# A change to a kernel

A Trainium2 kernel in raw Bass. Each change is traced through the code before it is run; then its result is given, and at the end why.

## The inputs

The reference program's inputs, by name, type and shape:

~~~text
L0_attn_a_x: float32 [16, 256, 128]
L0_attn_a_w_qkv: float32 [384, 128]
L0_attn_a_b_qkv: float32 [384]
L0_attn_a_w_out: float32 [128, 128]
L0_attn_a_b_out: float32 [128]
L0_attn_a_omega: float32 [2, 16, 8, 32]
L0_attn_a_quad_nodes: float32 [2]
L0_attn_a_quad_weights: float32 [2]
L0_attn_b_ln_g: float32 [128]
L0_attn_b_ln_b: float32 [128]
L0_attn_b_in_proj_w: float32 [512, 128]
L0_attn_b_conv_w: float32 [256, 1, 4]
L0_attn_b_conv_b: float32 [256]
L0_attn_b_x_proj_w: float32 [40, 256]
L0_attn_b_dt_proj_w: float32 [256, 8]
L0_attn_b_dt_proj_b: float32 [256]
L0_attn_b_A_log: float32 [256, 16]
L0_attn_b_D: float32 [256]
L0_attn_b_out_proj_w: float32 [128, 256]
L0_attn_b_glu_w: float32 [256, 128]
L0_attn_b_glu_b: float32 [256]
L0_ffn_w_gate: float32 [352, 128]
L0_ffn_w_up: float32 [352, 128]
L0_ffn_w_down: float32 [128, 352]
~~~

## The kernel

This version passes the check below. Parts that the changes do not touch are left out, as marked.

~~~python
from contextlib import ExitStack
import concourse.bass as bass
from concourse import mybir
ALU = mybir.AluOpType
ACT = mybir.ActivationFunctionType
AXIS = mybir.AxisListType
F32 = mybir.dt.float32
BF16 = mybir.dt.bfloat16
U32 = mybir.dt.uint32
P = 128
C = 128
BATCH, SEQ = 16, 256
SEQS = 2
TILES = SEQS * SEQ // P
TOK = SEQS * SEQ
# ... lines 16 to 18 left out
PAIRS = HEADS // 2
# ... lines 20 to 23 left out
CHUNKS = SEQ // P
HID = 352
FP4_BLOCK = 16
HCH = [(0, 128), (128, 128), (256, 96)]
INNER, STATES, TAPS, RANK = 256, 16, 4, 8
DT = INNER // P
SLOTS = SEQS * PAIRS
PARTS = 3
BC = 2 * STATES
LN_EPS = 1e-5
EXP_LOW, EXP_HIGH = 2.0611536224385579e-09, 4.8516519540979028e+08
EXPONENT = 0x7F800000
# ... lines 36 to 42 stand in the diff
        self.register, self.offset = register, offset
    def times(self, factor, plus):
        constant = self.offset * factor + plus
        return constant if self.register is None else self.register * factor + constant
class Turn:
    def __init__(self, register, i):
        offset = 0 if register is not None else i
        self.new, self.mid, self.old = [Group(register, offset - k) for k in range(3)]
        self.is_first = i == 0
        self.is_draining = i == GROUPS
        self.is_last = i == GROUPS + 1
        self.has_ffn_b = 2 <= i < GROUPS
        self.has_new = i < GROUPS
        self.has_mid = 1 <= i <= GROUPS
        self.has_old = i >= 2
class Events:
    def __init__(self, sem, per_group, unit):
        self.sem, self.per_group, self.unit = sem, per_group, unit
    def at(self, group, n):
        return group.times(self.per_group * self.unit, (2 * self.per_group + n) * self.unit)
def build(nc, x_in, w_qkv_t, b_qkv, w_out_t, b_out, omega_t, nodes, weights, ln_g, ln_b, in_wx_t,
# ... lines 64 to 71 left out
    def events(name, per_group, unit=1):
        e = Events(sem(name), per_group, unit)
        every_event.append(e)
        return e
    with ctx:
        bank = ctx.enter_context(nc.psum_tensor("bank", [P, 8, 512], F32))
        ident = sb("ident", [P, P])
        causal = sb("causal", [P, P])
        stack_id = sb("stack_id", [PARTS * BC, BC])
        spread = sb("spread", [PARTS * BC, BC, P], BF16)
# ... lines 82 to 109 left out
        wup = sb("wup", [P, HID])
# ... lines 111 to 122 left out
        znt = sb("znt", [P, SEQS, 2, SEQ])
# ... lines 124 to 142 left out
        bc_parts = sb("bc_parts", [PARTS * BC, TOK], BF16)
# ... lines 144 to 147 left out
        dtu = sb("dtu", [P, DT, TOK])
        decay = sb("decay", [P, 2, DT, SEQS, SEQ])
        state = sb("state", [P, STATE_BUFFERS, DT, TOK])
        c_row = sb("c_row", [P, STATE_BUFFERS, TOK])
        read = sb("read", [P, STATE_BUFFERS, DT, TOK])
# ... lines 153 to 171 left out
        class Norm:
            def __init__(self, name):
                self.stats = sb(name + "_stats", [P, TILES, 6])
                self.mean_var = sb(name + "_mv", [P, TILES, 2])
                self.rstd = sb(name + "_rstd", [P, TILES])
                self.counted = events(name + "_counted", 1)
                self.var = events(name + "_var", 1)
                self.eps = events(name + "_eps", 1)
                self.dev = events(name + "_rstd_ready", 1)
                self.normed = events(name + "_normed", TILES)
        class Quant:
            def __init__(self, name, n, rounded, magic):
                self.n, self.blocks = n, n // FP4_BLOCK
                self.scale = sb(name + "_scale", [P, self.blocks])
                self.inv = sb(name + "_inv", [P, self.blocks])
# ... lines 187 to 194 stand in the diff
                self.xq = sb(name + "_xq", [P, TILES * C])
                self.xqt = sb(name + "_xqt", [P, TOK])
                rounded = sb(name + "_rounded", [P, 2 * HID])
                magic = sb(name + "_magic", [P, 2 * HID])
                self.quant_x = Quant(name + "_qx", TILES * C, rounded, magic)
                self.tanh = self.h = self.hq = sb(name + "_h", [P, 2, HID])
                self.ht = sb(name + "_ht", [P, 2, 3, P])
                self.quant_h = Quant(name + "_qh", 2 * HID, rounded, magic)
                self.steps = events(name + "_vector_steps", 7 + 2 * 7)
                self.x_rounded = events(name + "_x_rounded", 1)
                self.xq_done = events(name + "_xq", 1)
                self.xt_ps = events(name + "_xt_in_psum", 1)
                self.xt = events(name + "_xt", 1)
                self.gates_ps = events(name + "_gates_in_psum", 2)
                self.gu_ps = events(name + "_gate_up_in_psum", 2)
                self.tanh_done = events(name + "_tanh", 2)
                self.gu_used = events(name + "_gate_up_used", 2)
                self.h_lifted = events(name + "_h_plus_magic", 2)
                self.h_rounded = events(name + "_h_rounded", 2)
                self.hq_done = events(name + "_hq", 2)
                self.ht_ps = events(name + "_ht_in_psum", 2)
                self.ht_done = events(name + "_ht", 2)
                self.down_ps = events(name + "_down_in_psum", 2)
                self.result = events(name + "_result", 2)
# ... lines 219 to 229 stand in the diff
                self.ht, self.quant_h = buffers_of.ht, buffers_of.quant_h
                self.steps = f.steps
                self.gates_ps, self.gu_ps, self.tanh_done = f.gates_ps, f.gu_ps, f.tanh_done
# ... lines 233 to 240 stand in the diff
        residual = events("a_residual_plus_bias", 1)
        xnt_ps = events("a_xnt_in_psum", 1)
# ... lines 243 to 245 left out
        v_done = events("a_v_biased", TILES)
# ... lines 247 to 255 left out
        znt_done = events("a_znt", SEQS)
# ... lines 257 to 268 left out
        att_done = events("a_attention", SEQS)
# ... lines 270 to 294 left out
        dt_pos_done = events("b_dt_positive", DT)
        dt_exp_done = events("b_dt_exp", 1)
# ... lines 297 to 304 stand in the diff
        read_done = events("b_read_out", STATES)
        y_ps = events("b_y_in_psum", STATES)
# ... lines 307 to 568 left out
        def _(act):
            def features_in(ga, s):
                act.wait_ge(proj_ps.sem, proj_ps.at(ga, s + 1))
                act.wait_ge(feat_done.sem, feat_done.at(ga, s - 1))
# ... lines 573 to 576 left out
            def decay_in(gb, s):
                if s == 0:
                    act.wait_ge(dt_done.sem, dt_done.at(gb, 1))
                act.wait_ge(state_done.sem, state_done.at(gb, s - 1))
                for k in range(DT):
                    last = act.activation(
                        decay[:, s % 2, k, :, 1:],
                        dt[:, k].rearrange("p (b t) -> p b t", b=SEQS)[:, :, 1:], ACT.Exp,
# ... lines 585 to 593 stand in the diff
                act.activation(s_sb[:, s % S_BUFFERS, :, P:SEQ], bank[:, 1:3, P:SEQ], ACT.Copy).then_inc(
                    s_cross_done.sem, 1)
            def context_t(group, b):
                act.wait_ge(ctx_ps.sem, ctx_ps.at(group, PAIRS * (b + 1)))
                act.wait_ge(ctx_tok_ps.sem, ctx_tok_ps.at(group, b))
                act.activation(ctx_t[:], bank[0:CR, 3], ACT.Copy).then_inc(ctx_t_done.sem, 1)
            def ffn_tanh(f, group, pair):
                act.wait_ge(f.gates_ps.sem, f.gates_ps.at(group, pair + 1))
                if f.reused:
                    act.wait_ge(f.gu_used.sem, f.gu_used.at(group, pair))
                act.activation(f.tanh[:], bank[:, f.bank:f.bank + 2, 0:HID], ACT.Tanh, scale=0.5
                               ).then_inc(f.tanh_done.sem, 1)
            def ffn_ht(f, group, pair):
# ... lines 607 to 610 left out
                act.activation(f.ht[0:96, :, 2], bank[0:96, f.bank:f.bank + 2, 2 * P:3 * P],
                               ACT.Copy).then_inc(f.ht_done.sem, 1)
            def attention_rest(turn, k):
                new, mid = turn.new, turn.mid
                if turn.has_mid and k == 0:
                    act.wait_ge(att_t_ps.sem, att_t_ps.at(mid, 1))
                    act.activation(att_t[:], bank[:, 0], ACT.Copy).then_inc(att_t_done.sem, 1)
                if turn.has_new and k == 2:
                    act.wait_ge(xnt_ps.sem, xnt_ps.at(new, 1))
                    act.activation(xnt_a[:], bank[:, 0], ACT.Copy).then_inc(xnt.sem, 1)
                if turn.has_new and k == 4:
                    for t in range(TILES):
# ... lines 623 to 625 left out
                        act.activation(
                            vext[:, t].rearrange("p g (h e) -> p g h e", e=CR + CE)[:, :, :, 0:HD],
                            bank[:, QKV_BANKS[t], 2 * C:3 * C].rearrange(
                                "p (g h d) -> p g h d", g=2, d=HD), ACT.Copy).then_inc(
                                    v_done.sem, 1)
# ... lines 631 to 634 left out
                if turn.has_mid and k == 5:
                    act.wait_ge(ffn_a.xt_ps.sem, ffn_a.xt_ps.at(mid, 1))
                    act.activation(ffn_a.xqt[:], bank[:, 0], ACT.Copy).then_inc(ffn_a.xt.sem, 1)
                if turn.has_mid and k in (6, 11):
                    ffn_tanh(ffn_a, mid, (k - 6) // 5)
                if turn.is_last and k in (0, 5):
                    ffn_tanh(ffn_b_aside, late, k // 5)
                if turn.is_last and k in (3, 7):
                    ffn_ht(ffn_b_aside, late, (k - 3) // 4)
                if turn.has_new and k == 7:
# ... lines 645 to 648 left out
                        rnorm_rough.sem, 1)
                if turn.has_new and k == 12:
# ... lines 651 to 657 stand in the diff
            def mixer_rest(turn, k):
                mid, old = turn.mid, turn.old
# ... lines 660 to 662 left out
                if turn.is_first and k == DERIVED:
                    act.wait_ge(turned, 1)
                    act.activation(wgate[:], bank[:, 4, 0:HID], ACT.Copy).then_inc(copied, 1)
                    act.activation(wup[:], bank[:, 5, 0:HID], ACT.Copy).then_inc(copied, 1)
                    act.activation(wdown[:, 0:2], bank[:, 6, 0:2 * P].rearrange("p (k c) -> p k c", c=P),
                                   ACT.Copy, scale=0.5).then_inc(copied, 1)
# ... lines 669 to 682 left out
                if turn.has_mid and k in (3, 4):
                    c = k - 3
                    act.wait_ge(xp_ps.sem, xp_ps.at(mid, c + 1))
                    act.wait_ge(y_ps.sem, y_ps.at(turn.old, STATES))
                    for t in range(TAPS):
                        last = act.activation(tapped[t][:, c], bank[:, 4 + c], ACT.Identity,
# ... lines 689 to 755 left out
        def _(dve):
# ... lines 757 to 790 left out
            def statistics(norm, group, src):
                for t in range(TILES):
                    last = dve.bn_stats(norm.stats[:, t], src[:, t])
# ... lines 794 to 796 left out
                for t in range(TILES):
                    last = dve.bn_aggr(norm.mean_var[:, t], norm.stats[:, t])
# ... lines 799 to 805 left out
            def round_start(f, group, q, values, guard, n):
# ... lines 807 to 815 left out
                dve.tensor_tensor(blocks(values), blocks(values), across(q.inv[:], q.blocks),
                                  ALU.mult).then_inc(step.sem, 1)
# ... lines 818 to 832 left out
            def ffn_input_end(f, group):
                q = f.quant_x
                round_end(f, group, q, f.xq[:], 0).then_inc(f.steps.sem, 1)
                dve.wait_ge(f.steps.sem, f.steps.at(group, 7))
                dve.tensor_tensor(q.rounded, q.rounded, q.magic, ALU.subtract).then_inc(
                    f.x_rounded.sem, 1)
                dve.wait_ge(f.x_rounded.sem, f.x_rounded.at(group, 1))
# ... lines 840 to 853 stand in the diff
                    dve.wait_ge(f.hq_done.sem, f.hq_done.at(group, pair))
                round_start(f, group, f.quant_h, f.h[:].rearrange("p t n -> p (t n)"), 2e-12,
                            8 + 7 * pair)
# ... lines 857 to 859 left out
            def ffn_result(f, group, pair, x_src, dst):
                dve.wait_ge(f.down_ps.sem, f.down_ps.at(group, pair + 1))
                tiles = slice(2 * pair, 2 * pair + 2)
                dve.tensor_tensor(
                    dst[:, tiles], f.out, x_src[:, tiles], ALU.add).then_inc(f.result.sem, 1)
            def features(ga, s):
                dve.wait_ge(exp_done.sem, exp_done.at(ga, s + 1))
                dve.tensor_scalar(expf[:, s % 2], expf[:, s % 2], EXP_LOW, EXP_HIGH,
                                             ALU.max, ALU.min).then_inc(clipped.sem, 1)
                dve.wait_ge(clipped.sem, clipped.at(ga, s + 1))
                dve.wait_ge(sq_done.sem, sq_done.at(ga, s + 1))
                dve.wait_ge(s_ps.sem, s_ps.at(ga, s - 1))
                dve.scalar_tensor_tensor(feat[:, s % 2], expf[:, s % 2], scale_f[:],
# ... lines 873 to 891 stand in the diff
                dve.tensor_tensor(
                    s_sb[:, s % S_BUFFERS].rearrange("p h (k t) -> p h k t", t=P)[:, :, 0:3:2],
                    bank[:, 1:3, 0:SEQ + P].rearrange("p h (k t) -> p h k t", t=P)[:, :, 0:3:2],
                    causal[:].unsqueeze(1).unsqueeze(1).broadcast_to([P, 2, CHUNKS, P]), ALU.mult).then_inc(
                        s_diag_done.sem, 1)
            def attention_out(ga, b):
                dve.wait_ge(ctx_tok_ps.sem, ctx_tok_ps.at(ga, b + 1))
                o = bank[:, 3, 0:CHUNKS * HEADS * (HD + 1)].rearrange("p (h e) -> p h e", e=HD + 1)
                dve.tensor_scalar(rden[:], o[:, :, HD], 1e-6, None, ALU.max
                                  ).then_inc(den_steps.sem, 1)
                dve.wait_ge(den_steps.sem, den_steps.at(ga, 2 * b + 1))
                dve.reciprocal(rden[:], rden[:]).then_inc(den_steps.sem, 1)
                dve.wait_ge(den_steps.sem, den_steps.at(ga, 2 * b + 2))
                dve.tensor_tensor(
                    att[:, CHUNKS * b:CHUNKS * (b + 1)].rearrange("p k (h d) -> p (k h) d", d=HD),
                    o[:, :, 0:HD], rden[:].unsqueeze(2).broadcast_to([P, CHUNKS * HEADS, HD]),
                    ALU.mult).then_inc(att_done.sem, 1)
            def attention_rest(turn, k):
# ... lines 910 to 916 left out
                if turn.has_mid and k == 2:
# ... lines 918 to 920 left out
                    dve.tensor_tensor(x1[:], bank[:, 1].rearrange("p (t c) -> p t c", c=C),
                                      xab[:], ALU.add).then_inc(x1_done.sem, 1)
                    dve.wait_ge(x1_done.sem, x1_done.at(mid, 1))
                    statistics(ffn_a.norm, mid, x1)
                if turn.has_mid and k == 3:
                    ffn_normalise(ffn_a, mid, x1)
                    ffn_input_start(ffn_a, mid)
                if turn.has_mid and k == 4:
                    ffn_input_end(ffn_a, mid)
                if turn.has_new and k == 6:
                    dve.wait_ge(squared.sem, squared.at(new, 1))
                    dve.tensor_reduce(
                        sumsq_qk[:], qk_sq[:].rearrange("p k (h d) -> p (k h) d", d=HD), AXIS.X,
                        ALU.add).then_inc(sumsq.sem, 1)
                    dve.wait_ge(sumsq.sem, sumsq.at(new, 1))
# ... lines 936 to 943 stand in the diff
                    for b in range(SEQS):
                        rows = slice(CHUNKS * b, CHUNKS * (b + 1))
                        cols = slice(CHUNKS * 2 * HEADS * b, CHUNKS * 2 * HEADS * (b + 1))
                        v = qk[:, rows].rearrange("p t (h d) -> p (t h) d", d=HD)
                        dve.tensor_tensor(
# ... lines 949 to 956 stand in the diff
                if turn.has_mid and k in (11, 14):
                    ffn_result(ffn_a, mid, (k - 11) // 3, x1, x2)
                if turn.has_mid and k == 15:
                    dve.wait_ge(ffn_a.result.sem, ffn_a.result.at(mid, 2))
                    statistics(norm_o, mid, x2)
            def mixer_rest_early(turn, k):
                old = turn.old
                if turn.has_old and k == 3:
                    dve.wait_ge(gate_tanh_done.sem, gate_tanh_done.at(old, 1))
                    dve.tensor_scalar(gate_t, gate_t, 0.5, 0.5, ALU.mult, ALU.add
                                      ).then_inc(gate_done.sem, 1)
                    dve.wait_ge(gate_done.sem, gate_done.at(old, 1))
                    dve.scalar_tensor_tensor(glu_t[:], bank[:, 6], bglu[:, 0:1], gate_t,
                                             ALU.add, ALU.mult).then_inc(glu_done.sem, 1)
                if turn.has_old and k == 4:
# ... lines 972 to 974 left out
                    dve.tensor_tensor(x3[:], bank[:, 6].rearrange("p (t c) -> p t c", c=C),
                                      xskip[:], ALU.add).then_inc(x3_done.sem, 1)
                    dve.wait_ge(x3_done.sem, x3_done.at(old, 1))
                    statistics(ffn_b.norm, old, x3)
            def mixer_rest(turn, k):
# ... lines 980 to 982 left out
                if turn.is_first and k == DERIVED:
                    dve.wait_ge(loaded, 16 * LOADS)
                    dve.tensor_scalar(convb[:], convb[:], 0.5, None, ALU.mult).then_inc(scaled, 1)
# ... lines 986 to 988 left out
                    dve.tensor_scalar(neg_a[:], neg_a[:], -1.0, None, ALU.mult).then_inc(scaled, 1)
                if turn.has_old and k == 0:
                    dve.wait_ge(y_ps.sem, y_ps.at(old, STATES))
# ... lines 992 to 1001 left out
                if turn.has_mid and k == 6:
                    for c in range(DT):
                        dve.wait_ge(tanh_z_done.sem, tanh_z_done.at(mid, c + 1))
                        dve.scalar_tensor_tensor(silu_z[:, c], tanh_z[:, c], 1.0, bank[:, 4 + c],
                                                 ALU.add, ALU.mult).then_inc(silu_z_done.sem, 1)
                    for c in range(DT):
                        dve.wait_ge(half_x_done.sem, half_x_done.at(mid, c + 1))
                        dve.wait_ge(tanh_x_done.sem, tanh_x_done.at(mid, c + 1))
                        dve.scalar_tensor_tensor(u[:, c], tanh_x[:, c], 1.0, half_x[:, c],
                                                 ALU.add, ALU.mult).then_inc(u_done.sem, 1)
                if turn.has_old and k == 4:
                    ffn_normalise(ffn_b, old, x3)
                    ffn_input_start(ffn_b, old)
                if turn.has_old and k == 5:
                    ffn_input_end(ffn_b, old)
# ... lines 1017 to 1023 stand in the diff
                    ffn_result(ffn_b, old, (k - 11) // 4, x3, x4)
# ... lines 1025 to 1033 stand in the diff
                if turn.has_new:
                    features(turn.new, 0)
                for k in range(SLOTS):
                    if turn.has_new:
                        if k + 1 < SLOTS:
                            features(turn.new, k + 1)
                    mixer_rest_early(turn, k)
                    if turn.has_new:
# ... lines 1042 to 1045 left out
                if turn.has_mid:
                    dve.wait_ge(dtu_done.sem, dtu_done.at(turn.mid, 1))
# ... lines 1048 to 1054 stand in the diff
            turns(dve, body)
        @block.tensor
        def _(pe):
            pe.wait_ge(built, BUILT)
            pe.wait_ge(attention_loaded, 16 * ATTENTION_LOADS)
            def transpose_tiles(dst, src):
                for t in range(TILES):
                    last = pe.transpose(dst[:, t * P:(t + 1) * P], src[:, t], ident[:])
                return last
            def project(ga, s):
                b, j = divmod(s, PAIRS)
                pe.wait_ge(znt_done.sem, znt_done.at(ga, b + 1))
                pe.wait_ge(sq_done.sem, sq_done.at(ga, s))
                pe.matmul(bank[:, 0], omega[:, j], znt[:, b], start=True, stop=True).then_inc(
                    proj_ps.sem, 1)
            def scores(ga, s, heads):
                pe.wait_ge(feat_done.sem, feat_done.at(ga, s + 1))
                pe.wait_ge(s_diag_done.sem, s_diag_done.at(ga, s))
                pe.wait_ge(s_cross_done.sem, s_cross_done.at(ga, s))
                for h in heads:
# ... lines 1075 to 1077 left out
                    last = pe.matmul(bank[:, 1 + h, SEQ:SEQ + P], f[:, SEQ + P:], f[:, P:SEQ],
                                     start=True, stop=True)
                if 1 in heads:
                    last.then_inc(s_ps.sem, 1)
            def context(ga, s, heads):
                b, j = divmod(s, PAIRS)
                pe.wait_ge(s_diag_done.sem, s_diag_done.at(ga, s + 1))
                pe.wait_ge(s_cross_done.sem, s_cross_done.at(ga, s + 1))
                if j == 0 and b > 0:
                    pe.wait_ge(att_done.sem, att_done.at(ga, b))
                for h in heads:
# ... lines 1089 to 1093 left out
                    last = pe.matmul(o[:, P:], vext[:, CHUNKS * b + 1, half, columns],
                                     s_sb[:, s % S_BUFFERS, h, SEQ:], start=False,
                                     stop=(head == HALF - 1))
                if 1 in heads:
                    last.then_inc(ctx_ps.sem, 1)
            def context_by_token(group, b):
                pe.wait_ge(ctx_t_done.sem, ctx_t_done.at(group, b + 1))
                for k in range(CHUNKS):
                    for half in range(2):
                        last = pe.transpose(
                            bank[:, 3, CR * (2 * k + half):CR * (2 * k + half + 1)],
# ... lines 1105 to 1116 stand in the diff
                        pe.wait_ge(ffn_b.xt.sem, ffn_b.xt.at(gb, 0))
                    else:
                        pe.wait_ge(ffn_b.result.sem, ffn_b.result.at(gb, 0))
# ... lines 1120 to 1126 stand in the diff
                for t in range(2):
                    tile = f.xqt[:, (2 * pair + t) * P:(2 * pair + t + 1) * P]
                    last = pe.matmul(bank[:, f.bank + t, 0:HID], tile, wgate[:], start=True,
                                     stop=True)
                last.then_inc(f.gates_ps.sem, 1)
# ... lines 1132 to 1140 stand in the diff
                pe.wait_ge(f.hq_done.sem, f.hq_done.at(group, pair + 1))
                for t in range(2):
                    for k, (c0, size) in enumerate(HCH):
                        last = pe.transpose(bank[0:size, f.bank + t, k * P:(k + 1) * P],
                                            f.hq[:, t, c0:c0 + size], ident[:])
                last.then_inc(f.ht_ps.sem, 1)
            def down(f, group, pair):
                pe.wait_ge(f.ht_done.sem, f.ht_done.at(group, pair + 1))
                if f.reused:
                    pe.wait_ge(f.result.sem, f.result.at(group, pair))
                for t in range(2):
                    for k, (c0, size) in enumerate(HCH):
                        last = pe.matmul(f.out[:, t],
                                         f.ht[0:size, t, k], wdown[0:size, k],
                                         start=(k == 0), stop=(k == 2))
                last.then_inc(f.down_ps.sem, 1)
            def attention_rest(turn, k):
                new, mid = turn.new, turn.mid
                if turn.has_mid and k == 0:
                    pe.wait_ge(att_done.sem, att_done.at(mid, SEQS))
                    transpose_tiles(bank[:, 0], att).then_inc(att_t_ps.sem, 1)
                if turn.has_mid and k == 1:
                    pe.wait_ge(att_t_done.sem, att_t_done.at(mid, 1))
                    for t in range(TILES):
                        last = pe.matmul(bank[:, 1, t * C:(t + 1) * C], att_t[:, t * P:(t + 1) * P],
                                         wout[:], start=True, stop=True)
                    last.then_inc(proj_out_ps.sem, 1)
# ... lines 1168 to 1178 stand in the diff
                                  wqkv[:], start=False, stop=True).then_inc(qkv_ps.sem, 1)
                if turn.has_new and k == 5:
                    pe.wait_ge(v_done.sem, v_done.at(new, TILES))
                if turn.has_mid and k == 5:
                    pe.wait_ge(ffn_a.xq_done.sem, ffn_a.xq_done.at(mid, 1))
                    transpose_tiles(bank[:, 0], ffn_a.xq[:].rearrange(
                        "p (t c) -> p t c", c=C)).then_inc(ffn_a.xt_ps.sem, 1)
# ... lines 1186 to 1211 stand in the diff
                        pe.wait_ge(znt_done.sem, znt_done.at(new, b))
# ... lines 1213 to 1219 stand in the diff
                mid, old = turn.mid, turn.old
                if turn.is_first and k == DERIVED:
                    pe.wait_ge(derived, DERIVED)
                    for w in range(2):
                        for h, (c0, size) in enumerate(HCH):
                            pe.transpose(bank[:, 4 + w, c0:c0 + size],
                                         wnat[0:size, (3 * w + h) * P:(3 * w + h + 1) * P],
                                         ident[0:size, 0:size])
                    for h, (c0, size) in enumerate(HCH):
                        last = pe.transpose(bank[0:size, 6, h * P:(h + 1) * P],
                                            wnat[:, 6 * P + c0:6 * P + c0 + size], ident[:])
                    last.then_inc(turned, 1)
# ... lines 1232 to 1234 left out
                if turn.has_old and k == 1:
                    pe.wait_ge(y_skip_done.sem, y_skip_done.at(old, 1))
                    for c in range(DT):
                        pe.wait_ge(y_done.sem, y_done.at(old, c + 1))
                        last = pe.matmul(bank[:, 6], wmix[:, c], y[:, c], start=(c == 0),
                                         stop=(c == DT - 1))
                    last.then_inc(mix_ps.sem, 1)
# ... lines 1242 to 1263 left out
                if turn.has_mid and k == 9:
# ... lines 1265 to 1267 left out
                    for c in range(DT):
                        last = pe.matmul(bank[0:PARTS * BC + RANK, 7], wx[:, c], u[:, c],
                                         start=(c == 0), stop=(c == DT - 1))
                    last.then_inc(xdbl_ps.sem, 1)
                if turn.has_mid and k in (10, 11):
                    c = k - 10
                    pe.wait_ge(xdbl_done.sem, xdbl_done.at(mid, 1))
                    pe.wait_ge(dt_pos_done.sem, dt_pos_done.at(mid, c))
                    pe.matmul(bank[:, 7], wdt[96:96 + RANK, c * P:(c + 1) * P],
                              xdbl[96:96 + RANK], start=True, stop=True).then_inc(dt_ps.sem, 1)
                if turn.has_old and k == 6:
                    pe.wait_ge(ffn_b.xq_done.sem, ffn_b.xq_done.at(old, 1))
                    transpose_tiles(bank[:, 6], ffn_b.xq[:].rearrange(
                        "p (t c) -> p t c", c=C)).then_inc(ffn_b.xt_ps.sem, 1)
                if not turn.has_ffn_b:
                    return
                if turn.has_old and k == 7:
                    pe.wait_ge(ffn_b.xt.sem, ffn_b.xt.at(old, 1))
# ... lines 1286 to 1291 left out
                if turn.has_old and k == 11:
                    gates(ffn_b, old, 1)
                if turn.has_old and k == 12:
                    if turn.has_mid:
                        pe.wait_ge(dt_pos_done.sem, dt_pos_done.at(mid, DT))
                    pe.wait_ge(ffn_b.result.sem, ffn_b.result.at(old, 1))
                    ups(ffn_b, old, 1)
            def body(turn):
                new, mid, old = turn.new, turn.mid, turn.old
# ... lines 1301 to 1309 stand in the diff
                        if k > 1:
# ... lines 1311 to 1322 stand in the diff
                            project(new, k + 1)
                        if k > 1:
                            context(new, k - 2, [0])
                        scores(new, k, [0])
                    if turn.has_ffn_b and k in (11, 15):
                        hidden_t(ffn_b, old, (k - 11) // 4)
                    if turn.has_new:
# ... lines 1330 to 1335 left out
                if turn.has_mid:
                    pe.wait_ge(spread_built, 1)
                    pe.wait_ge(parts_done.sem, parts_done.at(mid, 1))
                    if turn.is_draining:
# ... lines 1340 to 1346 stand in the diff
                if turn.is_last:
                    pe.wait_ge(ffn_b.xt.sem, ffn_b.xt.at(old, 1))
                    for pair, f in enumerate((ffn_b, ffn_b_last)):
                        gates(f, old, pair)
                        ups(f, old, pair)
                    for pair, f in enumerate((ffn_b, ffn_b_last)):
# ... lines 1353 to 1414 left out
~~~

## The check

Each version is built for the chip and then run in the instruction-level simulator with its race detector on. The run must end, and the outputs must be finite and agree with the reference within bounds. A version can fail by a data race, a semaphore race, a deadlock, NaN or inf, wrong values, a read of memory that it has not written, or a refusal by the build. The simulator fills memory that was never written with NaN and refuses most reads of bytes that still belong to an earlier tile. The race detector takes semaphore waits and drains, with what follows from them, as order. Queue order serves between TensorE's matmuls and transposes, except in the row-tile case below; on another engine it does not order a compute instruction's write after an earlier compute instruction's read, whatever the distance. It also counts as data races, when nothing orders them, two engines on one PSUM bank and 32-partition quadrant, reads included; two matmuls from different row tiles of one tiling mode into one bank and quadrant; and two Pool instructions in which different Q7 cores both read or both write the same 16 partitions, the cores being counted from each operand's start partition. A wait on an engine's compute instruction covers its earlier compute instructions. Most reads of SBUF or PSUM bytes last written under another tensor's name are refused, padding included.

## Change 1, to the kernel above

~~~diff
--- before.py
+++ after.py
@@ -36,7 +36,8 @@
 ROUND = 1.5 * 2.0 ** 22
 STATE_BUFFERS = 3
 S_BUFFERS = 3
-QKV_BANKS = [2, 3, 1, 0]
+QKV_BANKS = [2, 1, 0, 2]
+DRIVE_BANK, C_BANK, FIRST_C_BANK, Y_BANK = 4, 3, 7, 6
 assert SLOTS == STATES
 class Group:
     def __init__(self, register, offset):
@@ -187,8 +188,9 @@
                 self.rounded = rounded[:, 0:n]
                 self.magic = magic[:, 0:n]
         class Ffn:
-            def __init__(self, name, first_bank, result):
-                self.bank = first_bank
+            def __init__(self, name, first_bank, up_bank, result):
+                self.bank, self.up_bank = first_bank, up_bank
+                self.up_over_gate = up_bank == first_bank
                 self.out = result
                 self.reused = True
                 self.norm = Norm(name + "_ln")
@@ -219,11 +221,13 @@
         norm_a = Norm("a_ln")
         norm_o = Norm("b_outer_ln")
         norm_i = Norm("b_inner_ln")
-        ffn_a = Ffn("a_ffn", 0, bank[:, 2:4, HID:HID + C])
-        ffn_b = Ffn("b_ffn", 4, bank[:, 6, 0:2 * C].rearrange("p (t c) -> p t c", c=C))
+        ffn_a = Ffn("a_ffn", 1, 1, bank[:, 0, 0:2 * C].rearrange("p (t c) -> p t c", c=C))
+        ffn_b = Ffn("b_ffn", 4, 6, bank[:, 6, 0:2 * C].rearrange("p (t c) -> p t c", c=C))
         class FfnElsewhere:
-            def __init__(self, f, banks_of, buffers_of):
-                self.bank, self.out = banks_of.bank, banks_of.out
+            def __init__(self, f, first_bank, up_bank, result, buffers_of):
+                self.bank, self.up_bank = first_bank, up_bank
+                self.up_over_gate = up_bank == first_bank
+                self.out = result
                 self.reused = buffers_of is f
                 self.xqt = f.xqt
                 self.tanh, self.h, self.hq = buffers_of.tanh, buffers_of.h, buffers_of.hq
@@ -233,8 +237,8 @@
                 self.gu_used, self.h_lifted, self.h_rounded = f.gu_used, f.h_lifted, f.h_rounded
                 self.hq_done, self.ht_ps, self.ht_done = f.hq_done, f.ht_ps, f.ht_done
                 self.down_ps, self.result = f.down_ps, f.result
-        ffn_b_aside = FfnElsewhere(ffn_b, ffn_a, ffn_b)
-        ffn_b_last = FfnElsewhere(ffn_b, ffn_a, ffn_a)
+        ffn_b_aside = FfnElsewhere(ffn_b, ffn_a.bank, ffn_a.up_bank, ffn_a.out, ffn_b)
+        ffn_b_last = FfnElsewhere(ffn_b, 0, 2, bank[:, 2:4, HID:HID + C], ffn_a)
         late = Group(None, GROUPS - 2)
         x_loaded = events("x_loaded", 1, 16)
         stored = events("stored", 1, 16)
@@ -297,8 +301,9 @@
         dt_log_done = events("b_dt_log", 1)
         dt_done = events("b_dt", 1)
         dtu_done = events("b_dtu", 1)
-        bc_ps = events("b_bc_spread_in_psum", STATES)
+        b_ps = events("b_b_spread_in_psum", STATES)
         decay_done = events("b_decay", STATES)
+        c_ps = events("b_c_spread_in_psum", STATES)
         c_row_done = events("b_c_row", STATES)
         drive_done = events("b_drive", STATES)
         state_done = events("b_state", STATES)
@@ -585,9 +590,11 @@
                         scale=neg_a[:, k, s:s + 1])
                 last.then_inc(decay_done.sem, 1)
             def c_out(gb, s):
-                act.wait_ge(bc_ps.sem, bc_ps.at(gb, s + 1))
+                act.wait_ge(c_ps.sem, c_ps.at(gb, s + 1))
                 act.wait_ge(read_done.sem, read_done.at(gb, max(s + 1 - STATE_BUFFERS, 0)))
-                act.activation(c_row[:, s % STATE_BUFFERS], bank[:, 5], ACT.Copy).then_inc(c_row_done.sem, 1)
+                act.activation(c_row[:, s % STATE_BUFFERS],
+                               bank[:, FIRST_C_BANK if s == 0 else C_BANK], ACT.Copy).then_inc(
+                                   c_row_done.sem, 1)
             def cross(ga, s):
                 act.wait_ge(s_diag_done.sem, s_diag_done.at(ga, s + 1))
                 act.wait_ge(ctx_ps.sem, ctx_ps.at(ga, max(s + 1 - S_BUFFERS, 0)))
@@ -651,7 +658,7 @@
                     for b in range(SEQS):
                         act.wait_ge(znt_ps.sem, znt_ps.at(new, b + 1))
                         act.activation(
-                            znt[:, b], bank[:, 3].rearrange("p (k t) -> p k t", k=2), ACT.Copy
+                            znt[:, b], bank[:, 0].rearrange("p (k t) -> p k t", k=2), ACT.Copy
                         ).then_inc(znt_done.sem, 1)
                 if turn.has_mid and k in (10, 14):
                     ffn_ht(ffn_a, mid, (k - 10) // 4)
@@ -840,14 +847,15 @@
                 dve.tensor_tensor(blocks(f.xq[:]), blocks(q.rounded),
                                   across(q.scale[:], q.blocks), ALU.mult).then_inc(
                                       f.xq_done.sem, 1)
-            def hidden_start(f, group, pair):
+            def hidden_gate(f, group, pair):
                 dve.wait_ge(f.tanh_done.sem, f.tanh_done.at(group, pair + 1))
                 dve.scalar_tensor_tensor(
                     f.h[:], f.tanh[:], 1.0, bank[:, f.bank:f.bank + 2, 0:HID], ALU.add,
                     ALU.mult).then_inc(f.steps.sem, 1)
+            def hidden_up(f, group, pair):
                 dve.wait_ge(f.steps.sem, f.steps.at(group, 7 + 7 * pair + 1))
                 dve.wait_ge(f.gu_ps.sem, f.gu_ps.at(group, pair + 1))
-                dve.tensor_tensor(f.h[:], f.h[:], bank[:, f.bank + 2:f.bank + 4, 0:HID], ALU.mult
+                dve.tensor_tensor(f.h[:], f.h[:], bank[:, f.up_bank:f.up_bank + 2, 0:HID], ALU.mult
                                   ).then_inc(f.gu_used.sem, 1)
                 dve.wait_ge(f.gu_used.sem, f.gu_used.at(group, pair + 1))
                 if f.reused:
@@ -873,19 +881,18 @@
                                                       sqf[:, s % 2], ALU.mult, ALU.mult).then_inc(
                                                           feat_done.sem, 1)
             def drive(gb, s):
-                dve.wait_ge(bc_ps.sem, bc_ps.at(gb, s + 1))
-                dve.wait_ge(read_done.sem, read_done.at(gb, max(s + 1 - STATE_BUFFERS, 0)))
-                dve.tensor_tensor(
-                    state[:, s % STATE_BUFFERS], dtu[:], bank[:, 4].unsqueeze(1).broadcast_to([P, DT, TOK]),
-                    ALU.mult).then_inc(drive_done.sem, 1)
+                dve.wait_ge(b_ps.sem, b_ps.at(gb, s + 1))
+                driven = bank[:, DRIVE_BANK:DRIVE_BANK + DT]
+                dve.tensor_tensor(driven, dtu[:], driven, ALU.mult).then_inc(drive_done.sem, 1)
             def scan(gb, s):
                 dve.wait_ge(decay_done.sem, decay_done.at(gb, s + 1))
                 dve.wait_ge(drive_done.sem, drive_done.at(gb, s + 1))
+                dve.wait_ge(read_done.sem, read_done.at(gb, max(s + 1 - STATE_BUFFERS, 0)))
                 dve.tensor_tensor_scan(
                     state[:, s % STATE_BUFFERS].rearrange("p k t -> p (k t)"),
                     decay[:, s % 2].rearrange("p k b t -> p (k b t)"),
-                    state[:, s % STATE_BUFFERS].rearrange("p k t -> p (k t)"), 0.0, ALU.mult, ALU.add).then_inc(
-                        state_done.sem, 1)
+                    bank[:, DRIVE_BANK:DRIVE_BANK + DT].rearrange("p k t -> p (k t)"), 0.0,
+                    ALU.mult, ALU.add).then_inc(state_done.sem, 1)
             def mask(ga, s):
                 dve.wait_ge(s_ps.sem, s_ps.at(ga, s + 1))
                 dve.wait_ge(ctx_ps.sem, ctx_ps.at(ga, max(s + 1 - S_BUFFERS, 0)))
@@ -936,8 +943,9 @@
                     dve.tensor_scalar(sumsq_qk[:], sumsq_qk[:], 1e-24, None, ALU.max).then_inc(
                         sumsq_max.sem, 1)
                 if turn.has_mid and k in (7, 11):
-                    hidden_start(ffn_a, mid, (k - 7) // 4)
+                    hidden_gate(ffn_a, mid, (k - 7) // 4)
                 if turn.has_mid and k in (8, 12):
+                    hidden_up(ffn_a, mid, (k - 8) // 4)
                     hidden_end(ffn_a, mid, (k - 8) // 4)
                 if turn.has_new and k == 10:
                     dve.wait_ge(rnorm_done.sem, rnorm_done.at(new, 1))
@@ -949,8 +957,9 @@
                             v, v, rnorm[:, cols].unsqueeze(2).broadcast_to(
                                 [P, CHUNKS * 2 * HEADS, HD]), ALU.mult).then_inc(zn_done.sem, 1)
                 if turn.is_last and k in (1, 5):
-                    hidden_start(ffn_b_aside, late, (k - 1) // 4)
+                    hidden_gate(ffn_b_aside, late, (k - 1) // 4)
                 if turn.is_last and k in (2, 6):
+                    hidden_up(ffn_b_aside, late, (k - 2) // 4)
                     hidden_end(ffn_b_aside, late, (k - 2) // 4)
                 if turn.is_last and k in (5, 8):
                     ffn_result(ffn_b_aside, late, (k - 5) // 3, x3, x4)
@@ -1017,7 +1026,8 @@
                 if not turn.has_ffn_b:
                     return
                 if turn.has_old and k in (8, 12):
-                    hidden_start(ffn_b, old, (k - 8) // 4)
+                    hidden_gate(ffn_b, old, (k - 8) // 4)
+                    hidden_up(ffn_b, old, (k - 8) // 4)
                 if turn.has_old and k in (9, 13):
                     hidden_end(ffn_b, old, (k - 9) // 4)
                 if turn.has_old and k in (11, 15):
@@ -1025,9 +1035,9 @@
             def body(turn):
                 for k in range(SLOTS):
                     if turn.has_old:
+                        if k > 0:
+                            drive(turn.old, k)
                         scan(turn.old, k)
-                        if k + 1 < SLOTS:
-                            drive(turn.old, k + 1)
                     if turn.has_mid and k == 0:
                         attention_out(turn.mid, SEQS - 1)
                     attention_rest(turn, k)
@@ -1048,7 +1058,8 @@
                     drive(turn.mid, 0)
                 if turn.is_last:
                     for pair, f in enumerate((ffn_b, ffn_b_last)):
-                        hidden_start(f, turn.old, pair)
+                        hidden_gate(f, turn.old, pair)
+                        hidden_up(f, turn.old, pair)
                         hidden_end(f, turn.old, pair)
                     for pair, f in enumerate((ffn_b, ffn_b_last)):
                         ffn_result(f, turn.old, pair, x3, x4)
@@ -1105,12 +1116,16 @@
                             ctx_t[:, SEQ * half + P * k:SEQ * half + P * (k + 1)],
                             ident[0:CR, 0:CR])
                 last.then_inc(ctx_tok_ps.sem, 1)
-            def spread_bc(gb, s):
-                pe.wait_ge(drive_done.sem, drive_done.at(gb, s))
+            def spread_b(gb, s):
+                pe.wait_ge(state_done.sem, state_done.at(gb, s))
+                for k in range(DT):
+                    last = pe.matmul(bank[:, DRIVE_BANK + k], spread[:, s], bc_parts[:], start=True,
+                                     stop=True)
+                last.then_inc(b_ps.sem, 1)
+            def spread_c(gb, s):
                 pe.wait_ge(c_row_done.sem, c_row_done.at(gb, s))
-                pe.matmul(bank[:, 4], spread[:, s], bc_parts[:], start=True, stop=True)
-                pe.matmul(bank[:, 5], spread[:, STATES + s], bc_parts[:], start=True,
-                                   stop=True).then_inc(bc_ps.sem, 1)
+                pe.matmul(bank[:, FIRST_C_BANK if s == 0 else C_BANK], spread[:, STATES + s],
+                          bc_parts[:], start=True, stop=True).then_inc(c_ps.sem, 1)
             def sum_states(gb, s):
                 if s == 0:
                     if gb.register is None and gb.offset == GROUPS - 1:
@@ -1120,7 +1135,7 @@
                     pe.wait_ge(dt_pos_done.sem, dt_pos_done.at(gb, DT))
                 pe.wait_ge(read_done.sem, read_done.at(gb, s + 1))
                 for k in range(DT):
-                    last = pe.matmul(bank[:, 6 + k], ident[:], read[:, s % STATE_BUFFERS, k],
+                    last = pe.matmul(bank[:, Y_BANK + k], ident[:], read[:, s % STATE_BUFFERS, k],
                                      start=(s == 0), stop=(s == STATES - 1))
                 last.then_inc(y_ps.sem, 1)
             def gates(f, group, pair):
@@ -1132,9 +1147,11 @@
             def ups(f, group, pair):
                 if f.reused:
                     pe.wait_ge(f.gu_used.sem, f.gu_used.at(group, pair))
+                if f.up_over_gate:
+                    pe.wait_ge(f.steps.sem, f.steps.at(group, 7 + 7 * pair + 1))
                 for t in range(2):
                     tile = f.xqt[:, (2 * pair + t) * P:(2 * pair + t + 1) * P]
-                    last = pe.matmul(bank[:, f.bank + 2 + t, 0:HID], tile, wup[:], start=True,
+                    last = pe.matmul(bank[:, f.up_bank + t, 0:HID], tile, wup[:], start=True,
                                      stop=True)
                 last.then_inc(f.gu_ps.sem, 1)
             def hidden_t(f, group, pair):
@@ -1168,11 +1185,13 @@
                 if turn.has_new and k == 2:
                     pe.wait_ge(norm_a.normed.sem, norm_a.normed.at(new, TILES))
                     transpose_tiles(bank[:, 0], xn_a).then_inc(xnt_ps.sem, 1)
-                if turn.has_new and k == 3:
+                if turn.has_new and k in (3, 4):
                     pe.wait_ge(xnt.sem, xnt.at(new, 1))
-                    for t in range(TILES):
+                    for t in range(TILES - 1) if k == 3 else [TILES - 1]:
                         if QKV_BANKS[t] == 1:
                             pe.wait_ge(x1_done.sem, x1_done.at(mid, 1))
+                        if t == TILES - 1:
+                            pe.wait_ge(v_done.sem, v_done.at(new, 1))
                         pe.matmul(bank[:, QKV_BANKS[t], 0:3 * C], ones[:], bqkv[:], start=True,
                                   stop=False)
                         pe.matmul(bank[:, QKV_BANKS[t], 0:3 * C], xnt_a[:, t * P:(t + 1) * P],
@@ -1186,26 +1205,27 @@
                 if turn.has_mid and k == 6:
                     pe.wait_ge(ffn_a.xt.sem, ffn_a.xt.at(mid, 1))
                     gates(ffn_a, mid, 0)
+                if turn.has_mid and k == 7:
                     ups(ffn_a, mid, 0)
                 if turn.is_last and k == 0:
                     gates(ffn_b_aside, late, 0)
-                    ups(ffn_b_aside, late, 0)
+                if turn.is_last and k in (1, 5):
+                    ups(ffn_b_aside, late, (k - 1) // 4)
                 if turn.is_last and k in (3, 7):
                     hidden_t(ffn_b_aside, late, (k - 3) // 4)
                 if turn.is_last and k in (4, 8):
                     down(ffn_b_aside, late, (k - 4) // 4)
                 if turn.is_last and k == 4:
                     gates(ffn_b_aside, late, 1)
-                if turn.is_last and k == 3:
-                    ups(ffn_b_aside, late, 1)
+                if turn.has_mid and turn.has_new and k == 14:
+                    pe.wait_ge(znt_done.sem, znt_done.at(new, SEQS))
                 if turn.has_mid and k in (10, 14):
                     down(ffn_a, mid, (k - 10) // 4)
                 if turn.has_mid and k == 10:
                     gates(ffn_a, mid, 1)
-                if turn.has_mid and k == 9:
+                if turn.has_mid and k == 11:
                     ups(ffn_a, mid, 1)
                 if turn.has_new and k == 12:
-                    pe.wait_ge(ffn_a.gu_used.sem, ffn_a.gu_used.at(mid, 2))
                     pe.wait_ge(ffn_a.result.sem, ffn_a.result.at(mid, 1))
                     for b in range(SEQS):
                         pe.wait_ge(zn_done.sem, zn_done.at(new, b + 1))
@@ -1213,7 +1233,7 @@
                         for part in range(2):
                             for t in range(CHUNKS):
                                 last = pe.transpose(
-                                    bank[:, 3, (CHUNKS * part + t) * P:(CHUNKS * part + t + 1) * P],
+                                    bank[:, 0, (CHUNKS * part + t) * P:(CHUNKS * part + t + 1) * P],
                                     qk[:, CHUNKS * b + t, part * C:(part + 1) * C], ident[:])
                         last.then_inc(znt_ps.sem, 1)
             def mixer_rest(turn, k):
@@ -1301,9 +1321,11 @@
                 if turn.has_mid:
                     context_by_token(turn.mid, 1)
                 for k in range(SLOTS):
-                    if turn.has_old:
-                        if k + 1 < SLOTS:
-                            spread_bc(old, k + 1)
+                    if turn.has_old and k + 1 < SLOTS:
+                        if turn.has_mid and k == 0:
+                            pe.wait_ge(att_done.sem, att_done.at(mid, SEQS))
+                        spread_c(old, k + 1)
+                        spread_b(old, k + 1)
                     if turn.has_mid and k in (10, 14):
                         hidden_t(ffn_a, mid, (k - 10) // 4)
                     if turn.has_old:
@@ -1311,12 +1333,13 @@
                             sum_states(old, k - 2)
                     attention_rest(turn, k)
                 if turn.has_new:
+                    pe.wait_ge(ffn_a.result.sem, ffn_a.result.at(new, 0))
                     project(new, 0)
                 if turn.has_old:
                     sum_states(old, STATES - 2)
                     sum_states(old, STATES - 1)
                 if turn.has_new:
-                    pe.wait_ge(ffn_a.result.sem, ffn_a.result.at(new, 0))
+                    pe.wait_ge(c_row_done.sem, c_row_done.at(old, STATES))
                 for k in range(SLOTS):
                     if turn.has_new:
                         if k + 1 < SLOTS:
@@ -1340,7 +1363,10 @@
                         pe.wait_ge(silu_z_done.sem, silu_z_done.at(mid, DT))
                     else:
                         pe.wait_ge(ffn_b.ht_done.sem, ffn_b.ht_done.at(old, 2))
-                    spread_bc(mid, 0)
+                        pe.wait_ge(ffn_b.gu_used.sem, ffn_b.gu_used.at(old, 2))
+                    pe.wait_ge(dt_pos_done.sem, dt_pos_done.at(mid, DT))
+                    spread_c(mid, 0)
+                    spread_b(mid, 0)
                 if turn.has_new:
                     context(new, SLOTS - 2, [0, 1])
                     context(new, SLOTS - 1, [0, 1])
~~~

### Trace

1. Hunks in order.
 - Constants: `QKV_BANKS = [2, 1, 0, 2]`; drive in banks 4-5, C in 3 (first C in 7), Y in 6-7.
 - `Ffn`, `FfnElsewhere`: separate `up_bank`. ffn_a and aside have gates and ups in 1-2, result in bank 0; ffn_b has 4-5, 6-7 and result in 6; last has 0-1, 2-3 and result in 2:4.
 - Events: `bc_ps` becomes `b_ps` and `c_ps`.
 - ACT: `c_out` source bank; `znt` read from bank 0.
 - DVE: `hidden_start` split in two; `drive` in place in PSUM; `scan` reads PSUM and takes over the `read_done` wait; `drive` moves after the previous trip's `attention_rest`.
 - PE: `spread_b`, `spread_c`, `Y_BANK`, `ups` wait, QKV over k=3 and 4, ups moved to 7 and 11, znt into bank 0, several waits added, one moved, one removed.

2. Operand legality. `dve.tensor_tensor(driven, dtu[:], driven, ALU.mult)` has one PSUM input and an fp32 PSUM output. `tensor_tensor_scan` has SBUF decay, PSUM drive and an SBUF output. The Trainium skill's PSUM page permits one PSUM tensor input per VectorE instruction and 4-byte writes. Input and output of `drive` are the same access pattern, and a PSUM operand rules out the two-port mode. Each `spread_b` matmul fills one 512-column bank; banks 4 and 5 are contiguous, 1024 elements. Legal.

3. Drive and scan. For s=0, `spread_b(mid, 0)` comes after the second loop of the turn and `drive(turn.mid, 0)` waits `b_ps` 1. For s=1, PE at k=0 waits `state_done.at(gb, 1)`, so scan 0 has read 4-5 before they are rewritten. For s=15, PE at k=14 waits scan 14. Scan waits `drive_done` s+1, which orders the same-engine read. Does `state[s % 3]` lose protection? The `read_done` wait at max(s-2, 0) now stands in `scan`, the only writer of it in the state loop. Slot 0 at s=3 waits one read. Closed.

4. Can the later drive deadlock? DVE at k runs drive k, scan k, then `attention_rest(k)`. PE at k spreads k+1, needing scans 0..k and ACT's C copies 0..k, before its own `attention_rest(k)`. At k=0 PE also waits `att_done.at(mid, SEQS)`; DVE's `attention_out` follows scan 0, whose drive was done in the previous turn, and `context_by_token(turn.mid, 1)` is issued before the loop. No cycle in printed lines.

5. Bank 3. The token-order context is read by DVE at k=0; the added `att_done` wait precedes `spread_c(old, 1)`. Each later `spread_c` waits `c_row_done` s. Before the contexts of `new`, PE waits `c_row_done.at(old, STATES)`; `sum_states(15)` already needs reads that need that row. During the context accumulation no C goes to bank 3, because `spread_c(mid, 0)` uses bank 7. So no foreign start flag clears the context's bits.

6. Bank 7 for the first C. Its last tenants before that are xdbl, dt and ffn_b ups. The new waits `gu_used.at(old, 2)` and `dt_pos_done.at(mid, DT)` cover ups and dt, and the dt matmul waited `xdbl_done`. Then `sum_states(0)` at k=2 starts accumulating in 7: `spread_c(1)` at k=0 waited `c_row_done` 1, so ACT has read bank 7. Bank 6 keeps its ffn_b wait. Banks 4-5 before `spread_b(mid, 0)`: `ht_done` 2 covers the hidden transpose, and the draining branch waits `silu_z_done`.

7. QKV. At k=3, t=0,1,2 go to banks 2, 1, 0: bank 1 after `x1_done`, bank 0 after `xnt`; bank 2's old scores were read before the mid contexts. At k=4, t=3 reuses bank 2 after `v_done.at(new, 1)`. Does that cover the q/k copy of tile 0? The printed DVE steps between k=4 and k=6 read no QKV bank, and GpSimd cannot read PSUM, so the copy would be ACT's, before or beside v. ACT's wait and copy are in left-out lines 623 to 625, inside `for t`; a per-tile wait there makes the order live. Nothing printed contradicts that.

8. ffn_a in banks 1-2. PE k=5 waits `v_done` TILES; k=6 writes gates 0; ACT takes tanh at k=6; DVE `hidden_gate` at k=7 increments steps to 8. `ups` at k=7 waits 7+0+1 = 8, and the gate step itself waited tanh, so both readers are done. DVE k=8 runs `hidden_up`. At k=10 the hidden transpose waits `hq_done` 1, down waits `ht_done` 1, then gates 1 overwrites. At k=11 ups wait 7+7+1 = 15; pair 0 ends at 14 and the gate of pair 1 makes 15. DVE k=12 and the transpose at k=14 follow. This closes without a cycle.

9. Bank 0 in one turn: the transposes of `att` at k=0, xnt, QKV t=2, xqt at k=5, down 0 at k=10 after `ffn_a.xt`, result at DVE k=11. At k=12 znt waits `ffn_a.result` 1; the removed `gu_used` wait served bank 3, no longer written here. The second znt waits the first copy. At k=14 `znt_done` SEQS precedes down 1. After the loop `ffn_a.result.at(new, 0)`, moved ahead of `project(new, 0)`, means both mid results have been read. With no mid, project's own znt wait serves; with no new, znt is absent.

10. Scores then write banks 1-2. The last tenants are pair 1's hidden transposes, read by ACT; down 1 waited `ht_done` 2 on the same PE queue. Closed.

11. Mixer reuse of 4-5 in the second loop comes after `sum_states(15)`, whose `read_done` 16 follows scan 15. Both halves are free, though lines 1242 to 1263 are left out.

12. Last turn. Aside gates at k=0, tanh k=0, `hidden_gate` k=1, ups k=1 (steps 8), `hidden_up` k=2, transpose k=3, down to bank 0 at k=4, result DVE k=5. Pair 1: gates k=4, gate and ups k=5 (steps 15), `hidden_up` k=6, transpose k=7, down k=8, result k=8. DVE issues the gate before the result at k=5, so ups can go. `ffn_b_last` then writes 0-3: PE waits `ffn_b.xt.at(old, 1)`, and that copy follows DVE's `xq`, issued after the aside results; ACT's last C copy was needed earlier. Its down writes 2:4 columns 352-479 after `ht_done` 2.

13. Names and counts: all three uses of `bc_ps` printed in the old code are replaced, `f.steps` exists in both Ffn classes, `drive_done` stays at 16 per group, and one semaphore is added.

14. Every suspicion closes on a printed wait, apart from the unseen ACT lines at k=4. The riskiest new access is the t=3 QKV write over bank 2, closed by `pe.wait_ge(v_done.sem, v_done.at(new, 1))`; next is down 1 over znt in bank 0, closed by the `znt_done` wait at k=14. The forecast is a pass.

Verdict before the run: it passes the check (chance of passing: 85 in 100).

### Result

The version failed with a data race.

~~~text
PsumBankConflict: PSUM bank conflict (core 0): Activation READ(bank) and the earlier PE WRITE(bank) both use PSUM bank 0, partitions 0-31, and nothing orders them: the earlier instruction is PE instruction #21 and engine Activation is only synchronized with PE instructions through #20.
Prior Instruction I-3664 :  PE Matmult wait:S[a_proj_squared]>=32 out=[dt.float32@bank_set:[[4096, 128], [1, 512]]] in=[dt.float32@znt_set:[[1024, 128], [1, 512]], dt.float32@omega_set:[[1024, 128], [1, 128]]] start_tensor_calc=True stop_tensor_calc=True tile_size=(128, 128) tile_position=(0, 0)  update:S[a_proj_in_psum]++1
Current Instruction I-907 : ACT Activation wait:S[a_znt_in_psum]>=6 out=[dt.float32@znt_set+512:[[1024, 128], [1, 512]]] in=[dt.float32@bank_set:[[4096, 128], [1, 512]], 0, 1, 0] func=ActivationFunctionType.Copy  update:S[a_znt]++1
~~~

## Trying a fix

ACT's read of bank 0 waits `a_znt_in_psum` >= 6: group 0, 0*2 + 4 + 2, the copy for b=1. The earlier PE write waits `a_proj_squared` >= 32: `project(new, 0)` of group 0, slot 0, in the first turn, which has no mid. There b is 0, so `znt_done.at(ga, b + 1)` is 5: only the first copy has finished. The second transpose's own wait also asks for one copy. The change moved znt from bank 3 to bank 0, projection's bank, but guarded its new wait for SEQS copies with `turn.has_mid`. A repair that keeps znt in bank 0 must make PE wait for both copies before projection in every turn with new. Dropping `turn.has_mid` does this with the existing wait and keeps it ahead of down 1. `project(new, 0)` is the only printed projection exposed; each later one waits `sq_done.at(ga, s)` with s of 1 or more, which ACT raises after both copies.

~~~diff
--- before.py
+++ after.py
@@ -1218,5 +1218,5 @@
                 if turn.is_last and k == 4:
                     gates(ffn_b_aside, late, 1)
-                if turn.has_mid and turn.has_new and k == 14:
+                if turn.has_new and k == 14:
                     pe.wait_ge(znt_done.sem, znt_done.at(new, SEQS))
                 if turn.has_mid and k in (10, 14):
~~~

In the first turn PE now waits at k=14 for `znt_done` 6, which the second ACT copy raises, so the projection after the loop follows both reads. That copy needs only the transposes PE issued at k=12, so no cycle arises from printed lines. Turns with mid keep the same wait and count. The remaining risk is a fault this early one hid, chiefly in left-out ACT lines around banks 2, 3 and 7. Chance of passing: 85 in 100.

The patched version passed the check.

The run confirms that the wait for both copies, now made at k = 14 in every turn with `new`, removes the conflict and adds no deadlock; the patched version was not run on a chip. This is a cure, and it keeps the whole change. In the first turn PE waits a little before `project` needs it, but no printed PE work of that turn stands between the two. The pass left no hidden fault showing.

## Why change 1 failed

The deciding rule is the check's: two engines on one PSUM bank and quadrant need an order, reads included. The PSUM page of the Trainium skill states it too: a TensorE write beside a ScalarE read of one bank and quadrant raises `PSUM_COLLISION`. Before the change bank 3 held `znt`, so `project` wrote no bank that the copy still read. On a chip, if the two overlap, colliding reads return wrong data, and `start=True` overwrites values not yet copied (not run).

The trace in hindsight. Step 9 went wrong: "With no mid, project's own znt wait serves". It assumed that this wait covers both sequences and never put numbers in. The wait was enough while `znt` stood in bank 3, because it only had to show that `znt[:, 0]` was in SBUF.

Running the turn with `has_mid` false would have shown it: the k = 14 wait is skipped, and PE goes from the second transposes to `project` with no wait for the second copy. Step 14 repeated the error in "Every suspicion closes on a printed wait". The k = 14 wait does close the down 1 access, as that step says, but in a turn without a `mid` no wait ordered `project` after the second copy. The t = 3 write over bank 2, which it called the riskiest, stands unchanged in the patched version, which passed.

To carry over. When a result is moved into a PSUM bank that a later matmul writes, check that its waits, or what follows from them, order that matmul against every access of the bank and quadrant by another engine, and do so also in the pipeline's first turn, where waits guarded by `has_mid` are absent.
